# A change to a kernel

A Trainium2 kernel in raw Bass for eight cores. Each change is traced through the code before it is run; then its result is given, and at the end why.

## The inputs

From the reference program:

~~~python
kernel_name = 'mk_sandwich_d1_jaxref_2048_1a94cc'
~~~

The reference program's inputs, by name, type and shape, before any split over the cores:

~~~text
L0_attn_x: float32 [4, 4096, 2048]
L0_attn_wq: float32 [2048, 2048]
L0_attn_wk: float32 [512, 2048]
L0_attn_wv: float32 [512, 2048]
L0_attn_wo: float32 [2048, 2048]
L0_ffn_gate_w: float32 [8, 2048]
L0_ffn_gate_b: float32 [8]
L0_ffn_W1: float32 [8, 1024, 2048]
L0_ffn_W2: float32 [8, 2048, 1024]
L0_ffn_W3: float32 [8, 1024, 2048]
L0_ffn_Ws1: float32 [1024, 2048]
L0_ffn_Ws2: float32 [2048, 1024]
L0_ffn_Ws3: float32 [1024, 2048]
~~~

## The kernel

This version passes the check below. Parts that the changes do not touch are left out, as marked.

~~~python
import numpy as np
import ml_dtypes
from contextlib import ExitStack
import concourse.bass as bass
import concourse.mybir as mybir
from concourse.bass_utils import run_bass_kernel_spmd
F32 = mybir.dt.float32
BF16 = mybir.dt.bfloat16
I32 = mybir.dt.int32
AF = mybir.ActivationFunctionType
ALU = mybir.AluOpType
AX = mybir.AxisListType
B, S, D = 4, 4096, 2048
H, HKV, DH = 16, 4, 128
NKVG = H // HKV
CHUNK = 128
GRP = 512
TPG = GRP // 128
EPS = 1e-5
NEXP = 8
I_IN = 1024
SIZES = (768, 768, 768, 768, 512, 512, 384, 256, 256, 256, 128, 128, 128)
ORDER = (4, 10, 0, 7, 1, 11, 2, 8, 3, 12, 5, 9, 6)
NSLOT = len(SIZES)
# ... lines 25 to 33 stand in the diff
P13 = [j for j in PIECES if j < 8]
P2 = [j for j in PIECES if j >= 8]
NVS = 6
NEG_BIG = 1.0e30
NPRE, NMAIN = 4, 4
NG = NPRE + NMAIN
TP, TM = NPRE * GRP, NMAIN * GRP
NTILE = TM // 128
# ... lines 42 to 50 left out
def decay_tables():
    f32 = np.float32
    i = np.arange(1, H + 1, dtype=f32)
    lam = np.exp2((f32(-8.0) * i / f32(H)).astype(f32))
    r = np.arange(CHUNK, dtype=f32)
    dd = np.zeros((CHUNK, H * CHUNK), f32)
    qd = np.zeros((CHUNK, H * CHUNK), f32)
    kd = np.zeros((CHUNK, H), f32)
    kp = np.zeros((CHUNK, NPRE * TPG * H), f32)
    bb = np.zeros(H, f32)
    for h in range(H):
# ... lines 62 to 66 left out
        for c in range(NPRE * TPG):
            kp[:, c * H + h] = np.exp((-lam[h] * (f32(TP) - f32(1.0) - f32(c * CHUNK) - r)).astype(f32))
# ... lines 69 to 72 left out
    at, cols = {}, []
    def put(name, a):
        at[name] = sum(c.shape[1] for c in cols)
# ... lines 76 to 85 left out
SLOTS = [(sum(SIZES[:i]), SIZES[i], i) for i in ORDER]
# ... lines 87 to 93 left out
HALVES = {12: (1, 1, 2, 2, 2, 2, 1, 1), 10: (1, 1, 1, 2, 1, 2, 1, 1), 8: (1,) * 8,
          6: (1, 1, 1, 0, 1, 1, 1, 0), 4: (0, 1, 0, 1, 0, 1, 0, 1), 2: (0, 0, 0, 1, 0, 0, 0, 1)}
def block_number(kind, ga, i):
    first = ga * 8 if ga < NPRE else NPRE * 8 + (ga - NPRE) * 24
    return first + {"k": 0, "v": 4, "q": 8}[kind] + i
# ... lines 99 to 109 left out
        self.sem = sem
# ... lines 111 to 113 left out
    def up(self, *key, by=1):
        self.n += by
        self.value[key] = self.n
        return by
    def at(self, *key):
        return self.known[key] if self.known else 1
def build_program(known):
    nc = bass.Bass("TRN2", target_bir_lowering=False)
    signals = {}
    def din(name, shape, dtype=F32):
        return nc.dram_tensor(name, list(shape), dtype, kind="ExternalInput")
    x_in = din("x", (TM, D))
    xpre_in = din("xpre", (TP, D))
    wq_in = din("wq", (H * 128, D))
    wk_in = din("wk", (128, 16 * 512))
    wv_in = din("wv", (128, 16 * 512))
    wo_in = din("wo", (4, 128, H * 512))
# ... lines 131 to 141 left out
    cosm = din("cosm", (NMAIN, 128, GRP))
    sinm = din("sinm", (NMAIN, 128, GRP))
    ddiag_in = din("ddiag", (CHUNK, H * CHUNK))
    qdec_in = din("qdec", (CHUNK, H * CHUNK))
    kdm_in = din("kdm", (CHUNK, H))
    kdp_in = din("kdp", (CHUNK, NPRE * TPG * H))
    ident_in = din("ident", (128, 128), BF16)
    out_d = nc.dram_tensor("out", [TM, D], F32, kind="ExternalOutput")
    scr_x2 = nc.dram_tensor("scr_x2", [TM, D], F32, kind="Internal")
    scr_xn2 = nc.dram_tensor("scr_xn2", [TM, D], BF16, kind="Internal")
# ... lines 152 to 154 left out
    scr_y = nc.dram_tensor("scr_y", [ROWS, D], F32, kind="Internal")
    scr_o = nc.dram_tensor("scr_o", [NTILE, 128, H * 128], BF16, kind="Internal")
    scr_wq = nc.dram_tensor("scr_wq", [H * 128, D], BF16, kind="Internal")
    with ExitStack() as OUT:
        e = OUT.enter_context
        def signal(name):
            s = Signal(e(nc.semaphore(name)), known.get(name, {}))
            signals[name] = s
            return s
# ... lines 164 to 167 left out
        d_sin = [signal(f"d_sin{i}") for i in range(2)]
        d_x = [signal(f"d_x{i}") for i in range(3)]
        d_wqcv = [signal(f"d_wqcv{i}") for i in range(8)]
        d_wq = [signal(f"d_wq{i}") for i in range(NWQ)]
# ... lines 172 to 178 stand in the diff
        d_zero = signal("d_zero")
# ... lines 180 to 186 stand in the diff
        d_out = [signal(f"d_out{i}") for i in range(4)]
        pe_tp = signal("pe_tp")
        pe_d = signal("pe_d")
        pe_st = signal("pe_st"); pe_u = signal("pe_u")
        pe_s = signal("pe_s"); pe_o = signal("pe_o")
        pe_op = signal("pe_op"); pe_lg = signal("pe_lg")
        pe_hs = signal("pe_hs"); pe_rk = signal("pe_rk")
# ... lines 194 to 203 left out
        a_ag = signal("a_ag"); a_r = signal("a_r")
        a_hs = signal("a_hs"); a_h = signal("a_h"); a_y = signal("a_y"); a_out = signal("a_out")
        g_rope = signal("g_rope"); g_qt = signal("g_qt")
        g_vs = signal("g_vs"); g_x2 = signal("g_x2")
# ... lines 208 to 210 left out
        ident_s = e(nc.sbuf_tensor("ident_s", [128, 128], BF16))
# ... lines 212 to 216 left out
        zero_i = e(nc.sbuf_tensor("zero_i", [128, NCOL], I32))
# ... lines 218 to 220 left out
        def tensors(stack, t, specs, tag):
            for name, n, cols, dt in specs:
                made = [stack.enter_context(nc.sbuf_tensor(f"{tag}_{name}{i}", [128, cols], dt))
                        for i in range(n)]
                t[name] = made if n > 1 else made[0]
        A, Bt, C = {}, {}, {}
        with ExitStack() as PA:
            tensors(PA, A, (
                ("kfm", 1, HKV * GRP, BF16), ("v", 1, TPG * 512, BF16), ("ktok", 1, TPG * 512, BF16),
                ("vs", NVS, 512, BF16)), "a")
            with ExitStack() as first:
                tensors(first, A, (("q", 2, 4 * GRP, BF16), ("qt", 2, 4 * GRP, BF16)), "a")
            with ExitStack() as second:
                tensors(second, A, (("vsp", 4, 2048, BF16),), "a")
            tensors(PA, A, (
# ... lines 236 to 240 left out
                ("ddiag", 1, H * 128, BF16), ("qdec", 1, H * 128, BF16),
                ("kdm", 1, H, F32), ("kdp", 1, NPRE * TPG * H, F32),
                ("xn1T1", 1, 16 * GRP, BF16), ("wq", NWQ, D, BF16), ("wk", 1, 16 * 512, BF16),
                ("xn1T0", 1, 16 * GRP, BF16), ("x", 3, D, F32), ("xn1", 2, D, BF16),
                ("wv", 1, 16 * 512, BF16)), "a")
# ... lines 246 to 264 stand in the diff
                    ("q1", 128, F32), ("q2", 128, F32), ("q3", 128, F32),
                    ("small", 64, F32), ("rem", (NSLOT + 1) * 8, F32), ("dl", NSLOT * 8, F32),
                    ("ex", NSLOT, F32),
                    ("addr", 2 * NTILE, I32), ("row", 2 * NTILE, I32), ("tk", NCOL, I32),
                    ("i13", NSLOT * 8, I32), ("i2", NSLOT * 4, I32),
# ... lines 270 to 280 stand in the diff
        def _(sy):
            def load_x(n):
                src, row = (xpre_in, n * 128) if n < 16 else (x_in, (n - 16) * 128)
                if n >= 3:
                    sy.wait_ge(a_ln.sem, a_ln.at("a", n - 3))
                sy.dma_start(out=A["x"][n % 3][:], in_=src.ap()[row:row + 128, :]).then_inc(
                    d_x[n % 3].sem, d_x[n % 3].up(n, by=16))
            def load_rope(ga):
                c_in, s_in, g = (cosp, sinp, ga) if ga < NPRE else (cosm, sinm, ga - NPRE)
                if ga >= 2:
                    last = ("k", ga - 2, 3) if ga - 2 < NPRE else ("q", ga - 2, H - 1)
                    sy.wait_ge(v_d.sem, v_d.at(block_number(*last)))
                sy.dma_start(out=A["cos"][ga % 2][:], in_=c_in.ap()[g]).then_inc(
                    d_cos[ga % 2].sem, d_cos[ga % 2].up(ga, by=16))
                sy.dma_start(out=A["sin"][ga % 2][:], in_=s_in.ap()[g]).then_inc(
                    d_sin[ga % 2].sem, d_sin[ga % 2].up(ga, by=16))
            def load_wq(ga, h):
                if ga == NPRE:
                    sy.wait_ge(d_wqcv[h // 2].sem, d_wqcv[h // 2].at(h // 2))
                if h >= NWQ:
                    sy.wait_ge(pe_d.sem, pe_d.at(block_number("q", ga, h - NWQ)))
                elif ga > NPRE:
                    sy.wait_ge(pe_d.sem, pe_d.at(block_number("q", ga - 1, h + H - NWQ)))
                sy.dma_start(out=A["wq"][h % NWQ][:], in_=scr_wq.ap()[h * 128:(h + 1) * 128, :]).then_inc(
                    d_wq[h % NWQ].sem, d_wq[h % NWQ].up(ga, h, by=16))
            def store_o(ga, bk):
                g = ga - NPRE
                sy.wait_ge(a_o.sem, a_o.at(unit_number(ga, bk, TPG - 1)))
                sy.dma_start(out=scr_o.ap()[g * TPG:(g + 1) * TPG].rearrange("c p n -> p c n")[
                    :, :, bk * 512:(bk + 1) * 512],
                    in_=A["o"][bk % 2][:].rearrange("p (c n) -> p c n", c=TPG)).then_inc(
                        d_ost[bk % 2].sem, d_ost[bk % 2].up(ga, bk, by=16))
            def load_og(t):
                if t < 3:
                    sy.wait_ge(pe_d.sem, pe_d.at(block_number("k", NG - 1, 3)))
                    for i in range(2):
                        sy.wait_ge(d_ost[i].sem, d_ost[i].at(NPRE, 2 + i))
                else:
                    sy.wait_ge(pe_op.sem, pe_op.at(t - 3, 3))
# ... lines 320 to 322 left out
                sy.dma_start(out=Bt["og"][t % 3][:], in_=scr_o.ap()[t]).then_inc(
                    d_og[t % 3].sem, d_og[t % 3].up(t, by=16))
            def load_xb(t):
                if t == 0:
# ... lines 327 to 336 stand in the diff
            load_rope(0)
            sy.dma_start(out=A["kdp"][:], in_=kdp_in.ap()).then_inc(d_kdp.sem, d_kdp.up("t", by=16))
            for n in range(3, 8):
                load_x(n)
            load_rope(1)
            sy.dma_start(out=A["kdm"][:], in_=kdm_in.ap()).then_inc(d_kdm.sem, d_kdm.up("t", by=16))
            sy.dma_start(out=gb_s[:], in_=gb_in.ap()).then_inc(d_gb.sem, d_gb.up("gb", by=16))
            sy.dma_start(out=rtab[:], in_=rtab_in.ap()).then_inc(d_rtab.sem, d_rtab.up("t", by=16))
            sy.dma_start(out=tokid[:], in_=tokid_in.ap()).then_inc(d_tokid.sem, d_tokid.up("t", by=16))
            sy.dma_start(out=tri[:], in_=tri_in.ap()).then_inc(d_tri.sem, d_tri.up("t", by=16))
            sy.wait_ge(v_init.sem, v_init.at("zero"))
            sy.dma_start(out=scr_tok.ap().rearrange("(p c) o -> p (c o)", p=128), in_=zero_i[:]).then_inc(
                d_zero.sem, d_zero.up("t", by=16))
            for ga in range(NPRE):
                for n in range(4 * ga + 8, min(4 * ga + 12, NX + 3)):
                    load_x(n)
                load_rope(ga + 2)
            for h in range(NWQ):
                load_wq(NPRE, h)
            for ga in range(NPRE, NG):
                more = ga + 1 < NG
                if ga + 1 < NG and ga + 1 > NPRE + 1:
# ... lines 359 to 371 stand in the diff
                        store_o(ga, s // 4 - 2)
# ... lines 373 to 386 stand in the diff
                sy.dma_start(out=scr_xn2.ap()[t * 128:(t + 1) * 128, :], in_=Bt["xn2"][t % 2][:]).then_inc(
                    d_xn2st[t % 2].sem, d_xn2st[t % 2].up(t, by=16))
            sy.wait_ge(d_scat.sem, d_scat.at(NTILE - 1, 1))
            sy.dma_start(out=C["tk"][:], in_=scr_tok.ap().rearrange("(p c) o -> p (c o)", p=128)).then_inc(
                d_tk.sem, d_tk.up("t", by=16))
            def load_x2(t):
                if t >= 4:
                    sy.wait_ge(d_out[t % 4].sem, d_out[t % 4].at(t - 4))
                sy.dma_start(out=C["x2b"][t % 4][:], in_=scr_x2.ap()[t * 128:(t + 1) * 128, :]).then_inc(
                    d_x2b[t % 4].sem, d_x2b[t % 4].up(t, by=16))
            for s, dq, tt in Y_ORDER:
                n = y_number(s, dq, tt)
                if (s, dq, tt) == (NSLOT - 1, 0, 0):
# ... lines 400 to 405 stand in the diff
                    sy.wait_ge(a_y.sem, a_y.at(n))
                else:
                    sy.wait_ge(v_y.sem, v_y.at(n))
                row = SLOTS[s][0] + tt * 128
                sy.dma_start(out=scr_y.ap()[row:row + 128, dq * 512:(dq + 1) * 512],
                             in_=C["y"][n % NY][:]).then_inc(
                    d_yst[n % NY].sem, d_yst[n % NY].up(n, by=16))
            for n in range(len(Y_ORDER) - NY, len(Y_ORDER)):
                sy.wait_ge(d_yst[n % NY].sem, d_yst[n % NY].at(n))
            load_x2(2)
            for t in range(NTILE):
# ... lines 417 to 419 left out
                sy.dma_start(out=out_d.ap()[t * 128:(t + 1) * 128, :], in_=C["x2b"][t % 4][:]).then_inc(
                    d_out[t % 4].sem, d_out[t % 4].up(t, by=16))
# ... lines 422 to 424 left out
        def _(g_):
            def table(dst, src, sig):
                g_.dma_start(out=dst, in_=src).then_inc(sig.sem, sig.up("t", by=16))
# ... lines 428 to 431 left out
            def convert_wq(i):
                g_.dma_start(out=scr_wq.ap()[i * 256:(i + 1) * 256, :],
                             in_=wq_in.ap()[i * 256:(i + 1) * 256, :]).then_inc(
                    d_wqcv[i].sem, d_wqcv[i].up(i, by=16))
            conv = [0]
            def convert(n):
                for _ in range(n):
# ... lines 439 to 448 left out
                    g_.dma_start(out=dst.rearrange("r (h c) -> (r h) c", h=2),
                                 in_=src.rearrange("r (h c) -> (r h) c", h=2)).then_inc(
                        d_cv[j].sem, d_cv[j].up(e_, by=16))
            def rope_add(kind, ga, i, dst):
                r = rope_number(kind, ga, i)
                g_.wait_ge(v_d.sem, v_d.at(block_number(kind, ga, i)))
                g_.tensor_tensor(dst, A["rt1"][r % 2][:], A["rt2"][r % 2][:], ALU.add).then_inc(
                    g_rope.sem, g_rope.up(r))
            def scaled_main(n):
# ... lines 458 to 462 left out
                g_.wait_ge(v_d.sem, v_d.at(block_number("v", ga, c)))
# ... lines 464 to 469 left out
            for ga in range(NG):
                pre = ga < NPRE
                for kv in range(HKV):
                    if ga:
                        g_.wait_ge(pe_tp.sem, pe_tp.at("k", ga - 1, 1))
# ... lines 475 to 477 left out
                if pre:
                    for c in range(TPG):
# ... lines 480 to 483 left out
                        g_.wait_ge(v_d.sem, v_d.at(block_number("v", ga, c)))
                        dec = A["kdp"][:, (ga * TPG + c) * H:(ga * TPG + c + 1) * H]
# ... lines 486 to 502 left out
                for s in range(H):
# ... lines 504 to 506 left out
                    if i == 0:
# ... lines 508 to 510 left out
                        elif u == 0:
# ... lines 512 to 518 left out
                        A["qdec"][:, s * 128:(s + 1) * 128].rearrange(
                            "p (r i) -> p r i", r=1).broadcast_to([128, TPG, 128]), ALU.mult).then_inc(
                        g_qt.sem, g_qt.up(ga, s))
                    if s < 12:
                        scaled_main(unit_number(ga, bk + 1, i))
# ... lines 524 to 547 stand in the diff
            for i in range(2):
                g_.wait_ge(d_xn2st[i].sem, d_xn2st[i].at(NTILE - 2 + i))
            g_.wait_ge(v_r.sem, v_r.at("addr"))
            g_.wait_ge(d_zero.sem, d_zero.at("t"))
            g_.wait_ge(d_tokid.sem, d_tokid.at("t"))
            for t in range(NTILE):
                for k in range(2):
                    g_.indirect_dma_start(
                        out=scr_tok.ap(),
                        out_offset=bass.IndirectOffsetOnAxis(
                            ap=C["addr"][:, k * NTILE + t:k * NTILE + t + 1], axis=0),
                        in_=tokid[:, t:t + 1], in_offset=None).then_inc(
# ... lines 560 to 572 stand in the diff
                else:
                    s, j = (q - NRING - 8) // 12, (q - NRING - 8) % 12
                    if j < 8:
                        g_.wait_ge(pe_h.sem, pe_h.at(s, j, NBLK[s] - 1, 3))
                    else:
                        g_.wait_ge(pe_y.sem, pe_y.at(y_number(s, j - 8, SLOTS[s][1] // 128 - 1)))
            g_.wait_ge(d_tk.sem, d_tk.at("t"))
            for i in range(min(4, SLOTS[0][1] // 128)):
                gather_x(0, i)
# ... lines 582 to 591 stand in the diff
                        g_.wait_ge(d_cv[j].sem, d_cv[j].at(NEXP - 1))
                    if j in PIECES:
                        name, part, src = ("j13", P13, wb13) if j < 8 else ("j2", P2, wb2)
                        n, c0 = len(part), part.index(j)
# ... lines 596 to 598 left out
                    g_.indirect_dma_start(
                        out=C["ring"][q % NRING][:], out_offset=None, in_=src.ap(),
                        in_offset=bass.IndirectOffsetOnAxis(ap=ix, axis=0)).then_inc(
                        d_ring[q % NRING].sem, d_ring[q % NRING].up("r", s, j, by=16))
            for dq in range(4):
                q = 8 + 12 * NSLOT + dq
                ring_free(q)
                g_.dma_start(out=C["ring"][q % NRING][:],
                             in_=ws2f.ap()[dq * 128:(dq + 1) * 128, :]).then_inc(
                    d_ring[q % NRING].sem, d_ring[q % NRING].up("s2", dq, by=16))
            def gather_y(t):
                for k in range(2):
                    g_.indirect_dma_start(
                        out=C["yg"][k][t % NYG][:], out_offset=None, in_=scr_y.ap(),
                        in_offset=bass.IndirectOffsetOnAxis(
                            ap=C["row"][:, k * NTILE + t:k * NTILE + t + 1], axis=0)).then_inc(
                        d_yg[k][t % NYG].sem, d_yg[k][t % NYG].up(t, by=16))
            for n in range(len(Y_ORDER) - NY, len(Y_ORDER)):
                g_.wait_ge(d_yst[n % NY].sem, d_yst[n % NY].at(n))
            g_.wait_ge(pe_h.sem, pe_h.at(NSLOT - 1, 7, NBLK[NSLOT - 1] - 1, 3))
            for t in range(NYG):
                gather_y(t)
            for t in range(NTILE):
                g_.wait_ge(a_out.sem, a_out.at(t))
                g_.wait_ge(d_x2b[t % 4].sem, d_x2b[t % 4].at(t))
                g_.tensor_tensor(C["x2b"][t % 4][:], C["x2b"][t % 4][:], C["yg"][0][t % NYG][:],
                                 ALU.add).then_inc(g_out.sem, g_out.up(t))
# ... lines 626 to 629 left out
        def _(t_):
# ... lines 631 to 635 left out
            def transpose_x(n, half):
# ... lines 637 to 639 left out
                for kk in range(8):
                    k = half * 8 + kk
                    inst = t_.transpose(psT[:, kk * 128:(kk + 1) * 128],
                                        A["xn1"][n % 2][:, k * 128:(k + 1) * 128], ident_s[:])
                inst.then_inc(pe_tp.sem, pe_tp.up("a", n, half))
# ... lines 645 to 648 left out
            def project_k(ga, kv, ks):
# ... lines 650 to 657 left out
                if ks[-1] == 15:
                    inst.then_inc(pe_d.sem, pe_d.up(n))
            def project_v(ga, tt, ks):
# ... lines 661 to 668 left out
                if ks[-1] == 15:
                    inst.then_inc(pe_d.sem, pe_d.up(n))
            def project_q(ga, h):
# ... lines 672 to 678 left out
                inst.then_inc(pe_d.sem, pe_d.up(n))
# ... lines 680 to 710 left out
            def outputs(ga, bk, c):
# ... lines 712 to 715 left out
                t_.wait_ge(v_d.sem, v_d.at(block_number("v", ga, c)))
# ... lines 717 to 727 left out
            def transpose_k(ga, cp):
# ... lines 729 to 737 left out
                inst.then_inc(pe_tp.sem, pe_tp.up("k", ga, cp))
# ... lines 739 to 792 left out
            def transpose_b(t, half):
# ... lines 794 to 800 left out
                inst.then_inc(pe_tp.sem, pe_tp.up("b", t, half))
                tp_reader.append((v_tp, ("b", t, half)))
            def gate(t):
                t_.wait_ge(v_tp.sem, v_tp.at("b", t, 1))
                if t == 0:
                    t_.wait_ge(d_gw.sem, d_gw.at("t"))
                    t_.wait_ge(v_m.sem, v_m.at(unit_number(NG - 1, 3, 3)))
# ... lines 808 to 813 left out
            t_.wait_ge(v_d.sem, v_d.at(block_number("q", NG - 1, H - 1)))
            for t in range(NTILE):
                for dq in range(4):
                    n = t * 4 + dq
                    if n >= 6:
                        t_.wait_ge(a_ag.sem, a_ag.at((n - 6) // 4, (n - 6) % 4))
# ... lines 820 to 831 left out
                    inst.then_inc(pe_op.sem, pe_op.up(t, dq))
# ... lines 833 to 836 left out
            def shared(ic, tg, which):
                n = ic * NMAIN + tg
                bank = (4, 0, 2)[n % 3] + which
                if n >= 3:
                    p = ((n - 3) // NMAIN, (n - 3) % NMAIN)
                    if which == 0:
# ... lines 843 to 845 left out
                elif n:
                    t_.wait_ge(a_ag.sem, a_ag.at(NTILE - 1, 3))
                for k in range(16):
                    inst = t_.matmul(
                        ps[bank][:, :],
                        C["ring"][ic][:, which * 2048 + k * 128:which * 2048 + (k + 1) * 128],
                        C["xnh"][:, k * TM + tg * 512:k * TM + (tg + 1) * 512],
                        start=(k == 0), stop=(k == 15))
                inst.then_inc(pe_hs.sem, pe_hs.up(ic, tg, 1 + 2 * which))
            t_.wait_ge(a_ag.sem, a_ag.at(NTILE - 2, 3))
            for ic in range(8):
                t_.wait_ge(d_ring[ic].sem, d_ring[ic].at("s13", ic))
                for tg in range(NMAIN):
# ... lines 859 to 886 left out
                                         start=(j == 0), stop=(j == NTILE - 1))
                    inst.then_inc(pe_rk.sem, pe_rk.up("count"))
            nhalf = [0]
            def transpose_half():
# ... lines 891 to 897 stand in the diff
                    t_.wait_ge(v_tp.sem, v_tp.at("b", NTILE - 1, 1))
# ... lines 899 to 905 stand in the diff
            for s, (base, rows, place) in enumerate(SLOTS):
                nxt = SLOTS[s + 1][1] // 64 if s + 1 < NSLOT else 0
                w = rows // NBLK[s]
                t_.wait_ge(v_tp.sem, v_tp.at("x", tiles_before(s + 1) - 1, 1))
                for ic in range(8):
                    q = 8 + 12 * s + ic
                    t_.wait_ge(d_ring[q % NRING].sem, d_ring[q % NRING].at("r", s, ic))
                    for nb in range(NBLK[s]):
                        u = h_number(s, ic, nb)
                        pp = (u % 2) * 2
                        for which in range(2):
                            if u < 2:
                                t_.wait_ge(v_hs.sem, v_hs.at(7, NMAIN - 1))
                            elif which == 0:
# ... lines 920 to 922 left out
                            for k in range(16):
                                inst = t_.matmul(
                                    ps[pp + which][:, 0:w],
                                    C["ring"][q % NRING][
                                        :, which * 2048 + k * 128:which * 2048 + (k + 1) * 128],
# ... lines 928 to 936 stand in the diff
                    if dq == 0:
                        t_.wait_ge(v_h.sem, v_h.at(h_number(s, 7, NBLK[s] - 1)))
                    for tt in range(rows // 128):
                        n = y_number(s, dq, tt)
                        if n == 0:
                            t_.wait_ge(v_r.sem, v_r.at("addr"))
                        elif n >= 3 and (n - 3) % 2 == 0:
                            t_.wait_ge(a_y.sem, a_y.at(n - 3))
                        elif n >= 3:
                            t_.wait_ge(v_y.sem, v_y.at(n - 3))
                        for ic in range(8):
                            inst = t_.matmul(
                                ps[4 + n % 3][:, :],
                                C["hT"][:, ic * rows + tt * 128:ic * rows + (tt + 1) * 128],
                                C["ring"][q % NRING][:, ic * 512:(ic + 1) * 512],
# ... lines 952 to 958 left out
            for t in range(NTILE):
                for dq in range(4):
                    q = 8 + 12 * NSLOT + dq
                    n = t * 4 + dq
                    if t == 0:
                        t_.wait_ge(d_ring[q % NRING].sem, d_ring[q % NRING].at("s2", dq))
                    if n >= 7:
                        t_.wait_ge(v_out.sem, v_out.at("z", (n - 7) // 4, (n - 7) % 4))
                    for ic in range(8):
                        inst = t_.matmul(ps[n % 7][:, :],
                                         C["hs"][:, ic * TM + t * 128:ic * TM + (t + 1) * 128],
                                         C["ring"][q % NRING][:, ic * 512:(ic + 1) * 512],
# ... lines 971 to 973 left out
        def _(v):
# ... lines 975 to 993 left out
            def rope(kind, ga, i):
# ... lines 995 to 1000 left out
                v.wait_ge(pe_d.sem, pe_d.at(n))
# ... lines 1002 to 1027 left out
            def transposed_x(n, half):
                dv = A["xn1T"][n // TPG % 2][:].rearrange("p (k t) -> p k t", k=16)
                if n % TPG == 0 and half == 0 and n >= 2 * TPG:
                    v.wait_ge(pe_d.sem, pe_d.at(block_number("v", n // TPG - 2, 3)))
                v.wait_ge(pe_tp.sem, pe_tp.at("a", n, half))
# ... lines 1033 to 1042 left out
            for ga in range(NG):
# ... lines 1044 to 1052 left out
                for tt in range(TPG):
# ... lines 1054 to 1056 left out
                    v.wait_ge(pe_d.sem, pe_d.at(n))
# ... lines 1058 to 1085 left out
            def transposed_b(t, half):
                dv = Bt["xn2T"][:].rearrange("p (k t) -> p k t", k=16)
                if t == 0 and half == 0:
                    v.wait_ge(d_ost[0].sem, d_ost[0].at(NG - 1, 2))
                    v.wait_ge(d_ost[1].sem, d_ost[1].at(NG - 1, 3))
                    v.wait_ge(pe_o.sem, pe_o.at(unit_number(NG - 1, 3, 3)))
                v.wait_ge(pe_tp.sem, pe_tp.at("b", t, half))
# ... lines 1093 to 1095 left out
            def stats_b(t):
                v.wait_ge(g_x2.sem, g_x2.at(t))
                stats("b", t, Bt["ag"][t % 3], (2 * t + 1) % 8)
            for t in range(NTILE):
                slot = 2 * t % 8
                for dq in range(4):
                    v.wait_ge(pe_op.sem, pe_op.at(t, dq))
# ... lines 1103 to 1108 left out
                inst.then_inc(v_st.sem, v_st.up("bn", "ag", t))
# ... lines 1110 to 1133 left out
            def shared_h(count):
                for _ in range(count):
# ... lines 1136 to 1139 left out
                    v.wait_ge(pe_hs.sem, pe_hs.at(ic, tg, 3))
# ... lines 1141 to 1234 left out
            def transposed_half(s):
# ... lines 1236 to 1238 left out
                if i == 0 and half == 0:
                    if s >= 2:
                        v.wait_ge(pe_h.sem, pe_h.at(s - 2, 7, NBLK[s - 2] - 1, 3))
                    else:
                        v.wait_ge(pe_hs.sem, pe_hs.at(7, NMAIN - 1, 3))
                v.wait_ge(pe_tp.sem, pe_tp.at("x", n, half))
# ... lines 1245 to 1250 left out
            for s, (base, rows, place) in enumerate(SLOTS):
                nxt = SLOTS[s + 1][1] // 64 if s + 1 < NSLOT else 0
                w = rows // NBLK[s]
                for ic in range(8):
                    if ic == 0 and s:
                        v.wait_ge(pe_y.sem, pe_y.at(y_number(s, 0, 0) - 1))
                    for nb in range(NBLK[s]):
                        u = h_number(s, ic, nb)
                        v.wait_ge(a_h.sem, a_h.at(u))
                        v.wait_ge(pe_h.sem, pe_h.at(s, ic, nb, 3))
                        c0 = ic * rows + nb * w
                        v.tensor_tensor(C["hT"][:, c0:c0 + w], C["silu"][u % 2][:, 0:w],
                                        ps[(u % 2) * 2 + 1][:, 0:w], ALU.mult).then_inc(
                            v_h.sem, v_h.up(u))
# ... lines 1265 to 1267 left out
                for dq in range(4):
                    for tt in range(rows // 128):
# ... lines 1270 to 1273 left out
                        if n >= NY:
                            v.wait_ge(d_yst[n % NY].sem, d_yst[n % NY].at(n - NY))
                        v.tensor_copy(C["y"][n % NY][:], ps[4 + n % 3][:, :]).then_inc(
                            v_y.sem, v_y.up(n))
            for t in range(NTILE):
# ... lines 1279 to 1281 left out
                for dq in range(4):
# ... lines 1283 to 1285 left out
                    v.scalar_tensor_tensor(y1[:, cs], y1[:, cs], wtok[:, t:t + 1], ps[n % 7][:, :],
                                           ALU.mult, ALU.add).then_inc(
                        v_out.sem, v_out.up("z", t, dq))
                v.wait_ge(v_out.sem, v_out.n)
                v.scalar_tensor_tensor(y1[:], y2[:], wtok[:, NTILE + t:NTILE + t + 1], y1[:],
                                       ALU.mult, ALU.add).then_inc(v_out.sem, v_out.up("s", t))
# ... lines 1292 to 1296 left out
        def _(a):
# ... lines 1298 to 1314 left out
            def apply_x(n):
                if n >= 2:
                    a.wait_ge(pe_tp.sem, pe_tp.at("a", n - 2, 1))
# ... lines 1318 to 1320 left out
            def transposed_x(n, half):
                dv = A["xn1T"][n // TPG % 2][:].rearrange("p (k t) -> p k t", k=16)
                if n % TPG == 0 and half == 0 and n >= 2 * TPG:
                    ga = n // TPG - 2
                    last = ("v", ga, 3) if ga < NPRE else ("q", ga, H - 1)
                    a.wait_ge(pe_d.sem, pe_d.at(block_number(*last)))
                a.wait_ge(pe_tp.sem, pe_tp.at("a", n, half))
# ... lines 1328 to 1354 left out
            def transposed_k(ga):
                for cp in range(TPG // 2):
                    a.wait_ge(pe_tp.sem, pe_tp.at("k", ga, cp))
# ... lines 1358 to 1406 left out
            def apply_b(t):
                if t >= 2:
                    a.wait_ge(pe_tp.sem, pe_tp.at("b", t - 2, 1))
                    a.wait_ge(d_xn2st[t % 2].sem, d_xn2st[t % 2].at(t - 2))
                scales("b", t, (2 * t + 1) % 8)
                apply(Bt["xn2"][t % 2][:], Bt["ag"][t % 3][:], (2 * t + 1) % 8).then_inc(
                    a_ln.sem, a_ln.up("b", t))
            for t in range(NTILE):
# ... lines 1415 to 1418 left out
                for dq in range(4):
# ... lines 1420 to 1422 left out
                    apply(Bt["ag"][t % 3][:, cs], ps[(t * 4 + dq) % 6][:, :], 2 * t % 8).then_inc(
                        a_ag.sem, a_ag.up(t, dq))
# ... lines 1425 to 1427 left out
            for ic in range(8):
                for tg in range(NMAIN):
                    n = ic * NMAIN + tg
                    a.wait_ge(pe_hs.sem, pe_hs.at(ic, tg, 1))
                    if n >= 2:
                        a.wait_ge(v_hs.sem, v_hs.at((n - 2) // NMAIN, (n - 2) % NMAIN))
                    a.activation(C["silu"][n % 2][:], ps[(4, 0, 2)[n % 3]][:, :], AF.Silu).then_inc(
                        a_hs.sem, a_hs.up(ic, tg))
            for s, (base, rows, place) in enumerate(SLOTS):
                w = rows // NBLK[s]
                for ic in range(8):
                    for nb in range(NBLK[s]):
                        u = h_number(s, ic, nb)
                        a.wait_ge(pe_h.sem, pe_h.at(s, ic, nb, 1))
                        if u >= 2:
                            a.wait_ge(v_h.sem, v_h.at(u - 2))
                        else:
                            a.wait_ge(v_hs.sem, v_hs.at(7, NMAIN - 2 + u))
                        a.activation(C["silu"][u % 2][:, 0:w], ps[(u % 2) * 2][:, 0:w], AF.Silu).then_inc(
                            a_h.sem, a_h.up(u))
                for dq in range(4):
                    for tt in range(rows // 128):
# ... lines 1450 to 1453 left out
                        if n >= NY:
                            a.wait_ge(d_yst[n % NY].sem, d_yst[n % NY].at(n - NY))
                        a.activation(C["y"][n % NY][:], ps[4 + n % 3][:, :], AF.Copy).then_inc(
# ... lines 1457 to 1462 left out
def _stage_inputs(L0_attn_x, wq, wk, wv, wo, gate_w, gate_b, W1, W2, W3, Ws1, Ws2, Ws3):
    dd, qd, kd, kp, _ = decay_tables()
# ... lines 1465 to 1506 left out
def kernel(L0_attn_x, L0_attn_wq, L0_attn_wk, L0_attn_wv, L0_attn_wo,
# ... lines 1508 to 1516 left out
    _, counted = build_program({})
    nc, _ = build_program(counted)
# ... lines 1519 to 1524 left out
~~~

## The check

Each version is built for the chip and then run in the instruction-level simulator with its race detector on. The run must end, and the outputs must be finite and agree with the reference within bounds. A version can fail by a data race, a semaphore race, a deadlock, NaN or inf, wrong values, a read of memory that it has not written, or a refusal by the build. The simulator fills memory that was never written with NaN and refuses most reads of bytes that still belong to an earlier tile.

## Change 1, to the kernel above

~~~diff
--- before.py
+++ after.py
@@ -25,9 +25,10 @@
 ROWS = sum(SIZES)
 NCOL = ROWS // 128
 ROWS0 = max(SIZES[i] for i in ORDER[0::2])
-ROWS1 = 512
+ROWS1 = max(SIZES[i] for i in ORDER[1::2])
 NY = 12
 NYG = 4
+NXG = 6
 NRING = 8
 NWQ = 4
 PIECES = (0, 3, 6, 9)
@@ -172,7 +173,7 @@
         d_ost = [signal(f"d_ost{i}") for i in range(2)]
         d_wo = [signal(f"d_wo{i}") for i in range(4)]
         d_og = [signal(f"d_og{i}") for i in range(3)]
-        d_xb = [signal(f"d_xb{i}") for i in range(3)]
+        d_xb = [signal(f"d_xb{i}") for i in range(2)]
         d_x2st = [signal(f"d_x2st{i}") for i in range(3)]
         d_xn2st = [signal(f"d_xn2st{i}") for i in range(2)]
         d_rtab = signal("d_rtab"); d_tokid = signal("d_tokid"); d_tri = signal("d_tri")
@@ -180,7 +181,7 @@
         d_cv = {j: signal(f"d_cv{j}") for j in PIECES}
         d_ring = [signal(f"d_ring{i}") for i in range(NRING)]
         d_scat = signal("d_scat"); d_tk = signal("d_tk")
-        d_xg = [signal(f"d_xg{i}") for i in range(4)]
+        d_xg = [signal(f"d_xg{i}") for i in range(NXG)]
         d_yst = [signal(f"d_yst{i}") for i in range(NY)]
         d_yg = [[signal(f"d_yg{k}{i}") for i in range(NYG)] for k in range(2)]
         d_x2b = [signal(f"d_x2b{i}") for i in range(4)]
@@ -246,19 +247,22 @@
         A["xn1T"] = [A["xn1T0"], A["xn1T1"]]
         with ExitStack() as PB:
             tensors(PB, Bt, (
-                ("xn2T", 1, 16 * TM, BF16), ("xn2", 2, D, BF16), ("ag", 3, D, F32), ("x", 3, D, F32),
-                ("og", 3, H * 128, BF16), ("pad", 1, 1568, BF16), ("wo", 4, H * 512, BF16)), "b")
+                ("xn2T", 1, 16 * TM, BF16), ("xn2", 2, D, BF16), ("ag", 3, D, F32), ("x", 2, D, F32),
+                ("pad", 1, 3680, BF16), ("og", 3, H * 128, BF16), ("wo", 4, H * 512, BF16),
+                ("ring0", 1, 4096, BF16)), "b")
         with ExitStack() as PC:
             with ExitStack() as second:
                 tensors(second, C, (("xgT0", 1, 16 * ROWS0, BF16), ("xgT1", 1, 16 * ROWS1, BF16),
-                                    ("y", NY, 512, F32)), "c")
+                                    ("xgB", 2, D, BF16), ("y", NY, 512, F32)), "c")
             with ExitStack() as third:
                 tensors(third, C, (("yg0", 3, D, F32), ("x2b0", 2, D, F32), ("yg1", 1, D, F32),
                                    ("x2b1", 2, D, F32)), "c")
             tensors(PC, C, (("under_x", 1, 16 * TM, BF16), ("hs", 1, 8 * TM, BF16)), "c")
             with ExitStack() as fourth:
                 tensors(fourth, C, (("big", 1, NSLOT * 128, F32),), "c")
-            tensors(PC, C, (("hT", 1, 8 * ROWS0, BF16), ("xg", 4, D, BF16), ("silu", 2, 512, F32)), "c")
+            with ExitStack() as fourth:
+                tensors(fourth, C, (("yg3", 1, D, F32),), "c")
+            tensors(PC, C, (("hT", 1, 8 * ROWS0, BF16), ("xgA", 4, D, BF16), ("silu", 2, 512, F32)), "c")
             for name, cols, dt in (
                     ("lg", 128, F32), ("p", 128, F32), ("bs", 128, F32), ("t1", 128, F32),
                     ("t2", 128, F32), ("m1", 128, F32), ("m2", 128, F32), ("ms", 128, BF16),
@@ -270,11 +274,13 @@
                     ("j13", NSLOT * len(P13), I32), ("j2", NSLOT * len(P2), I32)):
                 tensors(PC, C, ((name, 1, cols, dt),), "c")
             with ExitStack() as fifth:
-                tensors(fifth, C, (("yg2", 4, D, F32),), "c")
-            tensors(PC, C, (("ring", NRING, 4096, BF16),), "c")
+                tensors(fifth, C, (("yg2", 3, D, F32),), "c")
+            tensors(PC, C, (("ring", NRING - 1, 4096, BF16),), "c")
         C["xgT"] = [C["xgT0"], C["xgT1"]]
-        C["yg"] = [C["yg0"][0:2] + C["yg2"][0:2], [C["yg0"][2], C["yg1"]] + C["yg2"][2:4]]
+        C["yg"] = [C["yg0"][0:2] + C["yg2"][0:2], [C["yg0"][2], C["yg1"], C["yg2"][2], C["yg3"]]]
         C["x2b"] = C["x2b0"] + C["x2b1"]
+        C["xg"] = C["xgA"] + C["xgB"]
+        C["ring"] = [Bt["ring0"]] + C["ring"]
         C["xnh"] = Bt["xn2T"]
         block = e(nc.Block())
         @block.sync
@@ -327,10 +333,10 @@
                     sy.wait_ge(pe_d.sem, pe_d.at(block_number("q", NG - 1, H - 1)))
                     sy.wait_ge(g_qt.sem, g_qt.at(NG - 1, H - 1))
                     sy.wait_ge(g_vs.sem, g_vs.at(unit_number(NG - 1, 3, TPG - 1)))
-                elif t >= 3:
-                    sy.wait_ge(g_x2.sem, g_x2.at(t - 3))
-                sy.dma_start(out=Bt["x"][t % 3][:], in_=x_in.ap()[t * 128:(t + 1) * 128, :]).then_inc(
-                    d_xb[t % 3].sem, d_xb[t % 3].up(t, by=16))
+                elif t >= 2:
+                    sy.wait_ge(g_x2.sem, g_x2.at(t - 2))
+                sy.dma_start(out=Bt["x"][t % 2][:], in_=x_in.ap()[t * 128:(t + 1) * 128, :]).then_inc(
+                    d_xb[t % 2].sem, d_xb[t % 2].up(t, by=16))
             sy.dma_start(out=ident_s[:], in_=ident_in.ap()).then_inc(d_tab.sem, d_tab.up("id", by=16))
             for n in range(3):
                 load_x(n)
@@ -359,13 +365,13 @@
                     load_rope(ga + 1)
                 x_at = {0: (4 * ga + 7, 4 * ga + 8), 5: (4 * ga + 9,), 9: (4 * ga + 10,)}
                 for s in range(H):
-                    for n in x_at.get(s, ()):
-                        if n < 4 * NG:
-                            load_x(n)
                     if s + NWQ < H:
                         load_wq(ga, s + NWQ)
                     elif more:
                         load_wq(ga + 1, s + NWQ - H)
+                    for n in x_at.get(s, ()):
+                        if n < 4 * NG:
+                            load_x(n)
                     if s == 0 and ga > NPRE:
                         store_o(ga - 1, 3)
                     if s % 4 == 0 and s > 4:
@@ -373,14 +379,15 @@
                     if not more and s in (8, 9, 10):
                         load_og(s - 8)
                 store_o(ga, 2)
-            for t in range(3):
+            for t in range(2):
                 load_xb(t)
             store_o(NG - 1, 3)
             for t in range(NTILE):
                 if t + 3 < NTILE:
                     load_og(t + 3)
-                    load_xb(t + 3)
                 sy.wait_ge(g_x2.sem, g_x2.at(t))
+                if t + 2 < NTILE:
+                    load_xb(t + 2)
                 sy.dma_start(out=scr_x2.ap()[t * 128:(t + 1) * 128, :], in_=Bt["ag"][t % 3][:]).then_inc(
                     d_x2st[t % 3].sem, d_x2st[t % 3].up(t, by=16))
                 sy.wait_ge(a_ln.sem, a_ln.at("b", t))
@@ -400,6 +407,7 @@
                     for i in range(3):
                         sy.wait_ge(d_x2st[i].sem, d_x2st[i].at(max(t for t in range(NTILE) if t % 3 == i)))
                     sy.wait_ge(pe_h.sem, pe_h.at(NSLOT - 2, 7, NBLK[NSLOT - 2] - 1, 3))
+                    sy.wait_ge(pe_tp.sem, pe_tp.at("x", NCOL - 1, 1))
                     load_x2(0)
                     load_x2(1)
                 if n % 2 == 0:
@@ -524,24 +532,27 @@
                     if ga == NG - 1 and s in (1, 4, 7, 10):
                         dq = s // 3
                         if dq == 0:
-                            g_.wait_ge(pe_d.sem, pe_d.at(block_number("q", NG - 2, H - 1)))
+                            g_.wait_ge(pe_d.sem, pe_d.at(block_number("v", NG - 1, TPG - 1)))
                             g_.wait_ge(pe_tp.sem, pe_tp.at("a", 4 * NG - 1, 1))
-                        if dq == 3:
-                            g_.wait_ge(pe_d.sem, pe_d.at(block_number("v", NG - 1, TPG - 1)))
                         g_.dma_start(out=Bt["wo"][dq][:], in_=wo_in.ap()[dq]).then_inc(
                             d_wo[dq].sem, d_wo[dq].up("w", by=16))
                     if s in (1, 4, 7, 10, 13) and ga + 1 < NG:
                         convert(1)
-            for t in range(NTILE):
-                g_.wait_ge(d_xb[t % 3].sem, d_xb[t % 3].at(t))
-                g_.wait_ge(a_ag.sem, a_ag.at(t, 3))
-                g_.tensor_tensor(Bt["ag"][t % 3][:], Bt["ag"][t % 3][:], Bt["x"][t % 3][:],
-                                 ALU.add).then_inc(g_x2.sem, g_x2.up(t))
-            for ic in range(8):
-                if ic % 2 == 0:
-                    g_.wait_ge(pe_op.sem, pe_op.at(NTILE - 1, ic // 2))
+            def load_s13(ic):
                 g_.dma_start(out=C["ring"][ic][:], in_=ws13f.ap()[ic * 128:(ic + 1) * 128, :]).then_inc(
                     d_ring[ic].sem, d_ring[ic].up("s13", ic, by=16))
+            for t in range(NTILE):
+                if t == 1:
+                    g_.wait_ge(pe_d.sem, pe_d.at(block_number("v", NG - 1, TPG - 1)))
+                    load_s13(0)
+                g_.wait_ge(d_xb[t % 2].sem, d_xb[t % 2].at(t))
+                g_.wait_ge(a_ag.sem, a_ag.at(t, 3))
+                g_.tensor_tensor(Bt["ag"][t % 3][:], Bt["ag"][t % 3][:], Bt["x"][t % 2][:],
+                                 ALU.add).then_inc(g_x2.sem, g_x2.up(t))
+            for ic in range(1, 8):
+                if ic == 1 or ic % 2 == 0:
+                    g_.wait_ge(pe_op.sem, pe_op.at(NTILE - 1, ic // 2))
+                load_s13(ic)
             convert(NEXP * len(PIECES) - conv[0])
             for i in range(3):
                 g_.wait_ge(d_x2st[i].sem, d_x2st[i].at(max(t for t in range(NTILE) if t % 3 == i)))
@@ -560,13 +571,15 @@
                         d_scat.sem, d_scat.up(t, k, by=16))
             def gather_x(s, i):
                 n = tiles_before(s) + i
-                if n >= 4:
-                    g_.wait_ge(pe_tp.sem, pe_tp.at("x", n - 4, 1))
+                if n >= NXG:
+                    g_.wait_ge(pe_tp.sem, pe_tp.at("x", n - NXG, 1))
+                elif n == 4:
+                    g_.wait_ge(pe_hs.sem, pe_hs.at(7, NMAIN - 1, 3))
                 col = SLOTS[s][0] // 128 + i
                 g_.indirect_dma_start(
-                    out=C["xg"][n % 4][:], out_offset=None, in_=scr_xn2.ap(),
+                    out=C["xg"][n % NXG][:], out_offset=None, in_=scr_xn2.ap(),
                     in_offset=bass.IndirectOffsetOnAxis(ap=C["tk"][:, col:col + 1], axis=0)).then_inc(
-                    d_xg[n % 4].sem, d_xg[n % 4].up(n, by=16))
+                    d_xg[n % NXG].sem, d_xg[n % NXG].up(n, by=16))
             def ring_free(q):
                 if q - NRING < 8:
                     g_.wait_ge(pe_hs.sem, pe_hs.at(q - NRING, NMAIN - 1, 3))
@@ -582,10 +595,8 @@
             g_.wait_ge(v_r.sem, v_r.at("index"))
             for s, (base, rows, place) in enumerate(SLOTS):
                 for j in range(12):
-                    if 4 <= j < 8 and s + 1 < NSLOT and j - 4 < SLOTS[s + 1][1] // 128:
+                    if 4 <= j < 10 and s + 1 < NSLOT and j - 4 < SLOTS[s + 1][1] // 128:
                         gather_x(s + 1, j - 4)
-                    if j >= 10 and s + 1 < NSLOT and j - 6 < SLOTS[s + 1][1] // 128:
-                        gather_x(s + 1, j - 6)
                     q = 8 + 12 * s + j
                     ring_free(q)
                     if s == 0 and j in PIECES:
@@ -891,7 +902,7 @@
                 n, half = nhalf[0] // 2, nhalf[0] % 2
                 nhalf[0] += 1
                 if half == 0:
-                    t_.wait_ge(d_xg[n % 4].sem, d_xg[n % 4].at(n))
+                    t_.wait_ge(d_xg[n % NXG].sem, d_xg[n % NXG].at(n))
                 if n or half:
                     t_.wait_ge(v_tp.sem, v_tp.at("x", n - 1 + half, 1 - half))
                 else:
@@ -899,7 +910,7 @@
                 for kk in range(8):
                     k = half * 8 + kk
                     inst = t_.transpose(psT[:, kk * 128:(kk + 1) * 128],
-                                        C["xg"][n % 4][:, k * 128:(k + 1) * 128], ident_s[:])
+                                        C["xg"][n % NXG][:, k * 128:(k + 1) * 128], ident_s[:])
                 inst.then_inc(pe_tp.sem, pe_tp.up("x", n, half))
             for _ in range(SLOTS[0][1] // 64):
                 transpose_half()
@@ -928,9 +939,10 @@
                                     C["xgT"][s % 2][:, k * rows + nb * w:k * rows + (nb + 1) * w],
                                     start=(k == 0), stop=(k == 15))
                             inst.then_inc(pe_h.sem, pe_h.up(s, ic, nb, 1 + 2 * which))
-                    if nxt:
-                        for _ in range(HALVES[nxt][ic]):
-                            transpose_half()
+                            if nxt and which == 0 and nb == 0 and HALVES[nxt][ic] == 2:
+                                transpose_half()
+                    if nxt and HALVES[nxt][ic]:
+                        transpose_half()
                 for dq in range(4):
                     q = 8 + 12 * s + 8 + dq
                     t_.wait_ge(d_ring[q % NRING].sem, d_ring[q % NRING].at("r", s, 8 + dq))
~~~

### Trace

1. Hunks in order.
 - Constants: `ROWS1` becomes the maximum over the odd slots; `NXG = 6` is new.
 - Semaphores: `d_xb` goes from 3 to 2, `d_xg` from 4 to 6.
 - B layout: `x` has 2 buffers, `pad` is larger and moves ahead of `og`, and `ring0` comes after `wo`.
 - C layout: `xgB`, `yg3`, `yg2` of 3 and `ring` of 7, with the lists rebuilt.
 - Sync: `load_xb` works modulo 2, `load_wq` goes before `load_x`, and there is a `pe_tp` wait before `load_x2(0)`.
 - GpSimd: the `wo` waits merge, `load_s13(0)` moves to t=1, `gather_x` works modulo 6 and its j range changes.
 - PE: the `xg` index, and one transpose half inside a block.

2. Slot sizes. ORDER gives 512, 128, 768, 256, 768, 128, 768, 256, 768, 128, 512, 256, 384. Even positions have maximum 768, odd positions 256. `xgT1` at 16*256 holds every odd slot, because its stride is the slot's own `rows`. NCOL is 5632/128 = 44.

3. B offsets in bytes per partition, from the phase base.
 - xn2T 0–65536, xn2 to 73728, ag to 98304, x to 114688, pad (7360) to 122048.
 - og to 134336, wo to 199872 (16384 each), ring0 to 208064.

4. C offsets.
 - xgT0 0–24576, xgT1 to 32768, xgB to 40960, y to 65536. That is exactly `under_x`, so y does not move.
 - yg0 to 24576, x2b0 to 40960, yg1 to 49152, x2b1 to 65536.
 - hs ends at 98304, hT at 110592, xgA at 126976, silu at 131072.
 - The small tables end near 138944, allowing for 32-byte rounding. Seven rings end near 196288, below ring0 at 199872. ring0 overlaps no C tensor.

5. Does it fit? The phase end goes from about 204480 to 208064. The Trainium skill gives about 208 KiB usable, which leaves about 4,800 bytes for the persistent tensors. `ident_s` takes 256 and `zero_i` 176; the others (`gb_s`, `rtab`, `tokid`, `tri` and more) have left-out shapes. The total cannot be closed, but tables of that kind are a few hundred bytes each. No refusal is shown.

6. C rings over `wo`. ring1 is 138944–147136, inside wo0 (134336–150720). ring2 spans wo0 and wo1, ring3 lies in wo1, ring4 spans wo1 and wo2, ring6 spans wo2 and wo3, ring7 lies in wo3. `if ic == 1 or ic % 2 == 0: g_.wait_ge(pe_op.sem, pe_op.at(NTILE - 1, ic // 2))` waits dq 0 for ring1, 1 for ring2, 2 for ring4, 3 for ring6. Each covers the highest `wo` touched.

7. The early `load_s13(0)`. ring0 lies past wo3, so only phase A can own its bytes. A ends with `wv`. The old waits (wo3 alone on "v", wo0 on "q") suggest an A end near 203840, so ring0 would overlap the tail of `wv`. `pe_d.at(block_number("v", NG - 1, TPG - 1))` covers its last read.

8. `wo` now begins 3968 bytes lower. On that estimate `wk` is 121920–138304, so wo0 overlaps the tail of `wk` as well as xn1T0. Is `wk` free at s=1 of the last group? The wait is now for "v" of NG-1, block 3, and `block_number` puts k before v. GpSimd also has already done the k `rope_add` calls, which wait `v_d`. For xn1T0, the last reader is q of group 6; GpSimd passed `v_d` of q(NG-2, 15) in its own previous pass. x and xn1 close with `pe_tp.at("a", 4 * NG - 1, 1)`. The removed q wait is covered.

9. Could that stronger wait at s=1 hang? At s=0 GpSimd needed DVE's q block 0, and DVE takes the v blocks before q. So v block 3 does not need GpSimd at s=1. The PE body is partly left out; nothing printed makes a cycle.

10. `og` at 122048 starts above the estimated end of `wq` (121920) and lies in `wk`. `load_og` for t<3 waits `pe_d` of ("k", NG-1, 3). Closed.

11. Small tables now over wo0: m2 (from 134144) through j2. DVE's loop waits `pe_op.at(t, dq)` for every t before the routing code, so routing written after it follows pe_op(15,3). The routing lines themselves are left out.

12. B `x` with two buffers. Tiles 0 and 1 load up front; tile 2 reuses slot 0 after `g_x2.at(0)`; tile 15 goes to slot 1 after g_x2(13). The store for t needs g_x2(t), which of the `x` tiles needs only x(t), already issued at t-2. Each `d_xb` slot has one load in flight. No cycle.

13. `load_wq` before `load_x`. At ga=4, s=0, `load_wq(4,4)` waits `pe_d` q(4,0), then x 23 and 24 load. q(4,0) uses group 4's tiles 16–19, so it needs neither. At s=5 and s=9 the delayed tiles 4ga+9 and 4ga+10 belong to group ga+2. No cycle is seen; the PE interleave is left out.

14. `gather_x` and xgB over `xnh`. Bytes 32768–40960 are read by the shared matmuls. n=4 (slot 1, tile 0, at s=0 j=4) waits `pe_hs.at(7, NMAIN - 1, 3)`; n=5 follows on the same issuing queue; n=10 waits pe_tp(4). All s13 weights were issued before, so the wait ends.

15. Gather trips. Slot 2's tiles n=5..10 wait on at most tile 4. n=11 waits tile 5, transposed during slot 1. In general n-6 falls in slot s or earlier, and the PE transposes those by slot s-1. Tile i=5 is issued at j=9, after ring j=8, which needs pe_h(s,0); the PE wants it only at ic 6. The range 4..9 gives all six tiles. No deadlock.

16. Transpose inside a block. For HALVES 2, one half follows which=0 of nb=0 and one follows the block, so the count is unchanged. The first waits `v_tp` of the prior half, which DVE evacuates after block ic-1. Then which=1 finishes, DVE multiplies and evacuates the first half, and the second half goes on. The matmul group of which=0 has stopped and its `pe_h` increment is attached before the transpose. DVE's calls at 1265–1267 are left out but need only the same count and order.

17. End phase. x2b0[0] covers xgT1, closed by `pe_h` of slot 11; x2b0[1] covers xgB, closed by the new `pe_tp.at("x", NCOL - 1, 1)`, whose transposes run during slot 11. yg2 covers rings 1–3, ending at 163520 where ring4 begins; the s2 pieces q=164..167 use rings 4–7. yg3 covers hT. Rings 1–3 and hT are last read by the final y matmuls, and the `d_yst` waits ahead of `gather_y` order those.

18. Weighing. No printed line leaves an overlap unordered. The remaining doubts are the persistent bytes of step 5 and the A layout inferred in steps 7 and 8. The riskiest new access is the gather into xgB over `xnh`, closed by `g_.wait_ge(pe_hs.sem, pe_hs.at(7, NMAIN - 1, 3))`. The forecast is a pass.

Verdict before the run: it passes the check (chance of passing: 81 in 100).

### Result

The version passed the check. It also gave the right result on a Trainium2 chip.

## Why change 1 passed

A near version failed with a data race:

~~~text
RaceCondition: Single-core race (core 0)
WRITE(c_yg23) without proper synchronization with prior op READ(c_ring3) which is PE instruction #12289, but this WRITE is only synchronized with PE instructions through #12256. The current op is SDMA packets on SWDGE queue 0 (qPoolDynamic) engines 0,1,2,3,4,5,6,7,8,9,10,11,12,13,14,15 (#300 on engine 0).
Prior Instruction I-16612 :  PE Matmult out=[dt.float32@ps4_set:[[512, 128], [1, 512]]] in=[dt.bfloat16@c_ring3_set:[[4096, 128], [1, 512]], dt.bfloat16@c_hs0_set+128:[[16384, 128], [1, 128]]] start_tensor_calc=True stop_tensor_calc=False tile_size=(128, 128) tile_position=(0, 0) 
[cut]
~~~

From that version to this one:

~~~diff
--- before.py
+++ after.py
@@ -261,4 +261,6 @@
             with ExitStack() as fourth:
                 tensors(fourth, C, (("big", 1, NSLOT * 128, F32),), "c")
+            with ExitStack() as fourth:
+                tensors(fourth, C, (("yg3", 1, D, F32),), "c")
             tensors(PC, C, (("hT", 1, 8 * ROWS0, BF16), ("xgA", 4, D, BF16), ("silu", 2, 512, F32)), "c")
             for name, cols, dt in (
@@ -273,8 +275,8 @@
                 tensors(PC, C, ((name, 1, cols, dt),), "c")
             with ExitStack() as fifth:
-                tensors(fifth, C, (("yg2", 4, D, F32),), "c")
+                tensors(fifth, C, (("yg2", 3, D, F32),), "c")
             tensors(PC, C, (("ring", NRING - 1, 4096, BF16),), "c")
         C["xgT"] = [C["xgT0"], C["xgT1"]]
-        C["yg"] = [C["yg0"][0:2] + C["yg2"][0:2], [C["yg0"][2], C["yg1"]] + C["yg2"][2:4]]
+        C["yg"] = [C["yg0"][0:2] + C["yg2"][0:2], [C["yg0"][2], C["yg1"], C["yg2"][2], C["yg3"]]]
         C["x2b"] = C["x2b0"] + C["x2b1"]
         C["xg"] = C["xgA"] + C["xgB"]
@@ -364,11 +366,11 @@
                 x_at = {0: (4 * ga + 7, 4 * ga + 8), 5: (4 * ga + 9,), 9: (4 * ga + 10,)}
                 for s in range(H):
-                    for n in x_at.get(s, ()):
-                        if n < 4 * NG:
-                            load_x(n)
                     if s + NWQ < H:
                         load_wq(ga, s + NWQ)
                     elif more:
                         load_wq(ga + 1, s + NWQ - H)
+                    for n in x_at.get(s, ()):
+                        if n < 4 * NG:
+                            load_x(n)
                     if s == 0 and ga > NPRE:
                         store_o(ga - 1, 3)
~~~

The riskiest place is the ring shift. `C["ring"] = [Bt["ring0"]] + C["ring"]` moves every C ring up one index, so `c_ring3` is `C["ring"][4]`. The final shared weights have q = 164..167, slots 4..7, so `c_ring3` holds the dq 0 piece, read for every t.

In the near version `yg2` had 4 tiles, 138944 to 171712. Its fourth, `c_yg23`, fills 163520–171712, exactly `c_ring3`. `gather_y(3)` with k = 1 writes it after only the `d_yst` waits and one `pe_h` wait, which reach the last y matmuls. The message's read, `c_ring3` with `c_hs0_set+128` into `ps4_set`, is t = 1, dq = 0, ic = 0. Its number, 12289, is 33 after 12256: likely the 32 matmuls of t = 0, then this one.

Now `("yg2", 3, D, F32)` ends at 163520, over slots 1..3 only, and `yg3` lies over `hT` at 98304. Both were last read by slot 12's y matmuls. Slot 12 has 3 × 4 = 12 = `NY` outputs, so the `d_yst` waits cover them. Before the shift, four tiles covered slots 0..3, free by then.

The deciding rule, from code and message: the first write of a buffer laid over another must be synchronized with the last reader of the bytes under it, here by a wait covering that reader.

The trace in hindsight. Step 17 decided it: "yg2 covers rings 1–3, ending at 163520 where ring4 begins; the s2 pieces q=164..167 use rings 4–7". It recounts right, and it is the place where the near version broke.

Steps 5, 7, 8, 9, 10, 11, 13 and 16 rested partly on left-out lines or an inferred phase A layout. The pass settles, for the build and simulator, that 208064 bytes plus the persistent tensors fit, and that the load order, the early `ring0` load and the split transposes neither race nor hang. Step 17 ranked as closed what step 18 put behind the gather into `xgB`.

To carry over. When a change shifts the index of tensors in a hand-laid ring, recompute which index each buffer overlaid on them covers, and check that the waits before its first write reach that index's last reader.
